# A change to a kernel

A Trainium2 kernel in raw Bass. Each change is traced through the code before it is run; then its result is given, and at the end why.

## The inputs

From the reference program:

~~~python
kernel_name = 'mk_flamingo_gated_d2_seqx_r8_944c7f'
~~~

The reference program's inputs, by name, type and shape:

~~~text
x: float32 [4, 256, 256]
ctx_2048: float32 [4, 256, 256]
mask_BxS2_ik0: int32 [4, 256]
g_xattn: float32 [2]
g_ffn: float32 [2]
L0_xattn_Wq: float32 [256, 256]
L0_xattn_bq: float32 [256]
L0_xattn_Wk: float32 [256, 256]
L0_xattn_bk: float32 [256]
L0_xattn_Wv: float32 [256, 256]
L0_xattn_bv: float32 [256]
L0_xattn_Wo: float32 [256, 256]
L0_xattn_bo: float32 [256]
L0_xattn_ln_gamma: float32 [256]
L0_xattn_ln_beta: float32 [256]
L0_xattn_residual_scale: float32 []
L0_ffn_W1: float32 [7, 256, 256]
L0_ffn_Wg: float32 [7, 256, 256]
L0_ffn_W2: float32 [7, 256, 256]
L0_ffn_Ws1: float32 [256, 256]
L0_ffn_Wsg: float32 [256, 256]
L0_ffn_Ws2: float32 [256, 256]
L0_ffn_gate_w: float32 [256, 7]
L0_ffn_gate_b: float32 [7]
L0_ffn_biases: float32 [7]
L1_xattn_Wi: float32 [768, 16]
L1_xattn_bi: float32 [16]
L1_xattn_Wf: float32 [768, 16]
L1_xattn_bf: float32 [16]
L1_xattn_ln_scale: float32 [256]
L1_ffn_w_gate: float32 [1024, 256]
L1_ffn_w_up: float32 [1024, 256]
L1_ffn_w_down: float32 [256, 1024]
~~~

## The kernel

This version passes the check below. Parts that the changes do not touch are left out, as marked.

~~~python
from contextlib import ExitStack
import numpy as np
import concourse.bass as bass
from concourse import mybir
P = 128
F32, F32R, BF16, U32, I32, F8 = (mybir.dt.float32, mybir.dt.float32r, mybir.dt.bfloat16, mybir.dt.uint32, mybir.dt.int32,
                                 mybir.dt.float8e4)
ALU = mybir.AluOpType
ACT = mybir.ActivationFunctionType
AX = mybir.AxisListType
K_TERM = (0, 0, 0, 1, 1, 1, 2, 2)
Q_TERM = (0, 1, 2, 0, 1, 2, 0, 1)
E50, EM50 = float(np.exp(50.0)), float(np.exp(-50.0))
EXP_BITS = 0x7F800000
FAR = -1e30
# ... lines 16 to 18 left out
        self.engine, self.sem, self.n = engine, sem, 0
    def add(self, instruction):
        instruction.then_inc(self.sem, 1)
        self.n += 1
        return self.n
    def wait(self, n=None):
        self.engine.wait_ge(self.sem, self.n if n is None else n)
# ... lines 26 to 28 left out
PROJECT_BANK = (4, 5, 6, 7, 4, 5, 4, 5)
W_NAMES = ("Wk", "Wq", "Wv", "Wo")
XT_BANK = (4, 4, 4, 4)
def turned_by(*what):
    return 1 + max(TURNS.index(t) for t in what)
# ... lines 34 to 40 stand in the diff
PE_WORK = dict(gate=1, up=1, out=1, score=1, values=1, cell_score=1, cell_values=1, gate_up=1, down=1)
def weave(main, side, keep=False):
    work = [sum(PE_WORK.get(name, 0) for name, _ in (m if isinstance(m, list) else [m])) for m in main]
# ... lines 44 to 54 left out
def step_order(NX):
    st = lambda name, *ix: [(name, i) for i in (ix or (0,))]
    plan = st("key_masks") + st("ln_in", 0) + st("ln_root", 0) + st("turn", 0, 1, 2) + st("bias_turn") + st("project", 0) + st("turn", 3)
    plan += st("ln_out", 0) + st("project", 2) + st("turn", 4, 5) + st("mask_turn") + st("project", 1)
    def attention(g, first=0):
        late = [[], [], [], []]
# ... lines 61 to 82 left out
    rest = [st("values", 4) + st("clamp", 20, 21) + st("values_copy", 4) + st("route_rank", 0), st("clamp", 22, 23) + st("route_weigh", 0)]
# ... lines 84 to 100 left out
    plan += weave(flat([expert(k) for k in range(3)]), rest + attention(6, 4) + attention(7, 4) + attention_end(7))
    plan += st("w_split", 3)
    chain = st("delta_in", 1) + st("delta_root", 1) + st("delta_mid", 1) + st("delta_out", 1) + st("ln_in", 3) + st("ln_root", 3) + st("ln_out", 3)
    plan += weave(expert(3, 0) + expert(4, 1) + expert(5, 2), chain)
# ... lines 105 to 122 stand in the diff
        return [st("cell_values", g) + st("cell_values_copy", g), st("turn3", g) + st("cell_normalise", g)]
    def prepare(n):
        return st("ln_in", 4 + n) + st("ln_root", 4 + n) + st("ln_out", 4 + n) + st("xt", 2 + n) + st("q_high", 2 * n, 2 * n + 1) \
            + st("gate_rows", n) + st("q_split", 2 * n) + st("gate_math", n) + st("q_split", 2 * n + 1)
    def finish(n):
        return st("cell_in", n) + st("cell_mid", n) + st("cell_out", n) + st("ln_in", 6 + n) + st("ln_root", 6 + n) + st("ln_out", 6 + n)
# ... lines 129 to 133 left out
    def stage_d(j):
# ... lines 135 to 140 left out
        part = lambda hf: [] if tile is None else st("gate_up", 2 * tile + hf) + st("product", 2 * tile + hf)
        turn_early = j >= 2 and j - 2 < len(line) and line[j - 2] is not None and line[j - 2][1] is None
        early, late = (now("q_turn", 2), []) if turn_early else ([], now("q_turn", 2))
# ... lines 144 to 151 left out
def flamingo_layers(nc, a, out):
    B, S, D = a["x"].shape
    NT = B * S // P
    KC = D // P
    H = 16
    HD = D // H
    HC = H // KC
# ... lines 159 to 161 left out
    HALF = 512
    NH = B * S // HALF
    TH = HALF // P
    VS = HD + 1
    LN_EPS, CELL_EPS = 1e-5, 1e-6
    with ExitStack() as ctx_:
        place = {}
        def sb(name, shape, dt=F32):
            place[name] = -(-nc.sbuf_base // 32) * 32
            return ctx_.enter_context(nc.sbuf_tensor(name, shape, dt))
# ... lines 172 to 178 left out
        xnT = sb("xnT", [P, KC, NT * P])
# ... lines 180 to 184 left out
        silu_sb = sb("silu_sb", [P, 2, HALF])
        WR = 3
        wexp = sb("wexp", [P, WR, 3, KC, D])
        krep = sb("krep", [P, 2, HC, HALF], BF16)
        qrep = sb("qrep", [P, 2, HC, HALF], BF16)
        parts = sb("parts", [P, 4, 3, HALF], BF16)
        probs = sb("probs", [P, 2, HC, 2 * S])
        vaug = sb("vaug", [P, NT, H * VS + 15])
        pvs = sb("pvs", [P, 2, 512])
# ... lines 194 to 206 left out
        mx_sc = sb("mx_sc", [P, 2, 16])
        mx_top = sb("mx_top", [P, 2, 16])
        mam = sb("mam", [P, 32])
# ... lines 210 to 218 stand in the diff
        bkm = sb("bkm", [P, 2, KC])
        arows = sb("arows", [P, 4, D])
        bv, bo, lng, lnb = (arows[:, q, :] for q in range(4))
        lsc = sb("lsc", [P, D])
# ... lines 223 to 234 left out
        wgi = sb("wgi", [P, 3, KC, 2, H])
        wgate = sb("wgate", [P, 4, 2, 32])
        bif = sb("bif", [P, 2])
        st = sb("st", [P, NT, 6])
# ... lines 239 to 243 left out
        dri = sb("dri", [P, 2, TH])
        lg = sb("lg", [P, 8, TH, NE])
        lgs = sb("lgs", [P, 6, TH])
# ... lines 247 to 255 stand in the diff
        inter = wexpf[:, 1024:3072].rearrange("p (r t) -> p r t", r=2)
        sil2 = wexpf[:, 3072:4096].rearrange("p (r t) -> p r t", r=2)
        q8 = parts[:, 0, 0:2, :].rearrange("p a t -> p (a t)").bitcast(F8).rearrange("p (r t) -> p r t", r=2)
# ... lines 259 to 261 left out
        NQ = NT + NH
        q_half = {0: 0, 4: 1}.get
        q_tile = lambda k: k - 1 if k < 4 else k - 2
        def q_source(k):
# ... lines 266 to 272 stand in the diff
        xnT_r = sb_rounded("xnT_r", [P, KC, NT * P], "xnT")
        wexp_r = sb_rounded("wexp_r", [P, WR, 3, KC, D], "wexp")
# ... lines 275 to 278 left out
        bank = ctx_.enter_context(nc.psum_tensor("bank", [P, 8, 512], F32))
        part_dram = nc.dram_tensor("part_dram", (2, 4, 3, P, HALF), BF16, kind="Internal").ap()
        names = """ctx_loaded0 ctx_loaded1 x_loaded0 x_loaded1 qkb_loaded mask_loaded bv_loaded small_loaded late_loaded router_loaded gate_loaded
            idf_made idb_made vones_made consts_made gscaled tanh_done x_beta
            mask_copied later_made small_turned bias_placed mask_placed
            turned evacuated projected kmask_made key_rows0 key_rows1 query_rows0 query_rows1 v_projected v_placed
            normed xt_turned xt_evacuated ck_stored cq_stored
            scores_done exp_done clamp_done pv_done pv_copied t1_done ctx_normed t2_done t2_copied
# ... lines 287 to 293 stand in the diff
        names += [f"w_loaded{i}" for i in range(4)] + [f"mx_loaded{i}" for i in range(2)]
        names += [f"{n}_loaded{i}" for n in ("wg", "w2") for i in range(WR)]
# ... lines 296 to 298 left out
        tiles = lambda ap: ap.rearrange("b s d -> (b s) d").rearrange("(i p) d -> p i d", p=P)
        rows = lambda ap: ap.rearrange("(c p) d -> p c d", p=P)
        x_dram, ctx_dram, out_dram = tiles(a["x"]), tiles(a["ctx_2048"]), tiles(out)
        def stack_load(eng, dst, slot, which, unit, terms, signal):
            for g in range(8):
                src = part_dram[which, unit, terms[g]].rearrange("(j r) t -> r j t", r=16)
                eng.dma_start(dst[16 * g:16 * g + 16, slot, :, :], src).then_inc(signal, 16)
# ... lines 306 to 314 left out
        def group(g):
            return g // 4, g // 2 % 2, 2 * (g // 4) + g % 2, (g % 2) * S
# ... lines 317 to 334 left out
        def _(sp):
# ... lines 336 to 346 left out
            def load_expert(k, which):
                e = k % (NE + 1)
                for j in which:
                    src = a["L0_ffn_Ws" + "1g2"[j]] if e == 0 else a["L0_ffn_W" + "1g2"[j]][e - 1]
                    signal = s[f"w2_loaded{k % WR}" if j == 2 else f"wg_loaded{k % WR}"]
                    sp.dma_start(wexp[:, k % WR, j, :, :], rows(src)).then_inc(signal, 16)
            def load_mx(i):
# ... lines 354 to 359 left out
                sp.dma_start(dst, src).then_inc(s[f"mx_loaded{i % 2}"], 16)
# ... lines 361 to 364 left out
            def up(w):
                k = w // 2
                if w % 2 == 1 and k + WR < NK:
                    sp.wait_ge(s["b_done"], w + 1)
                    load_expert(k + WR, (0, 1))
            def out(o):
                k = o // 2
                if o % 2 == 1 and k + WR < NK:
                    sp.wait_ge(s["o_done"], o + 1)
                    load_expert(k + WR, (2,))
            def mx_quantise(i):
                if i + 2 < NMX:
                    sp.wait_ge(s["mx_quant"], i + 1)
                    load_mx(i + 2)
            def q_split(u):
# ... lines 380 to 386 stand in the diff
                    sp.wait_ge(s["ck_stored"], 16 * 4)
                    sp.wait_ge(s["scores_done"], 32)
                    for u in range(2):
# ... lines 390 to 396 stand in the diff
                sp.wait_ge(s["x_final"], i + 1)
                sp.dma_start(out_dram[:, i, :], x[:, i, :]).then_inc(s["out_stored"], 16)
            first_experts()
            steps = dict(up=up, out=out, mx_quantise=mx_quantise, q_split=q_split, ln_in=ln_in,
                         cell_values=cell_values, last=last)
# ... lines 402 to 404 left out
            sp.wait_ge(s["out_stored"], 16 * NT)
        @block.gpsimd
        def _(gp):
# ... lines 408 to 410 left out
            gp.affine_select(out=identf[:, :], in_=identf[:, :], compare_op=ALU.not_equal, fill=1.0, base=0,
                             pattern=[[-1, P]], channel_multiplier=1).then_inc(s["idf_made"], 1)
            gp.wait_ge(s["idf_made"], 1)
            gp.tensor_copy(identb[:, :], identf[:, :]).then_inc(s["idb_made"], 1)
# ... lines 415 to 417 left out
            gp.memset(vaug[:, :, :], 1.0).then_inc(s["vones_made"], 1)
# ... lines 419 to 421 left out
            blocks = lambda ap: ap.unsqueeze(2).broadcast_to([P, ap.shape[1], 32])
            def mx_quantise(i):
# ... lines 424 to 431 left out
                gp.tensor_tensor(b3(mq[:, i % 2, :]), b3(y), blocks(mx_sc[:, i % 2, :]), ALU.mult).then_inc(s["mx_quant"], 1)
            def quantise(k):
# ... lines 434 to 446 left out
            gp.wait_ge(s["normed"], NT)
            for i in range(TH):
# ... lines 449 to 469 stand in the diff
            for j, nm in enumerate(("Wi", "Wf")):
                for r in range(3):
                    gp.dma_start(wgi[:, r, :, j, :], a["L1_xattn_" + nm][r * D:(r + 1) * D, :].rearrange("(c p) h -> p c h", p=P)).then_inc(s["gate_loaded"], 16)
            gp.wait_ge(s["evacuated"], len(TURNS))
            gp.wait_ge(s["a_done"], 2)
            for u in range(4):
                n, c = u // 2, u % 2
                src, rest = ctxT[:, c, HALF * n:HALF * n + HALF], mt1
# ... lines 478 to 483 left out
                gp.tensor_tensor(parts[:, u, 2, :], rest, parts[:, u, 1, :], ALU.subtract).then_inc(s["kl1"], 1)
                gp.wait_ge(s["kl1"], u + 1)
                gp.dma_start(part_dram[1, u].rearrange("a p t -> p a t"), parts[:, u, :, :]).then_inc(s["ck_stored"], 16)
            def x_split(n):
# ... lines 488 to 491 left out
                gp.tensor_tensor(x_low[n], xnT[:, :, HALF * n:HALF * n + HALF], x_high[n].bitcast(F32),
                                 ALU.subtract).then_inc(s["x_low_ready"], 1)
            x_split(0)
            gp.wait_ge(s["gate_loaded"], 16 * 14)
            seq.wait()
            for j in range(2):
# ... lines 498 to 505 stand in the diff
            def w_split(k):
                gp.wait_ge(s["w_high_ready"], k - SPLIT_FROM + 1)
                raw = wexp[:, k % WR, 0:2, :, :].rearrange("p j c d -> p (j c d)").rearrange("p (q o) -> p q o", o=P)
                low = wexp_r[:, k % WR, 0:2, :, :].rearrange("p j c d -> p (j c d)").rearrange("p (q o) -> p q o", o=P)
                gp.tensor_tensor(low, raw, w_high[k % 2].bitcast(F32), ALU.subtract).then_inc(s["w_low_ready"], 1)
            def q_split(u):
# ... lines 512 to 514 left out
                gp.wait_ge(s["qh1"], u + 1)
                seq.add(gp.tensor_tensor(mt1, xnT[:, c, HALF * n:HALF * n + HALF], parts[:, u, 0, :], ALU.subtract))
                seq.wait()
# ... lines 518 to 528 stand in the diff
        @block.tensor
        def _(pe):
            read_by = {}
            def claim(b, reader, count):
                if b in read_by:
                    pe.wait_ge(*read_by[b])
                read_by[b] = (s[reader], count)
# ... lines 536 to 540 left out
            def bias_turn(_):
                pe.wait_ge(s["qkb_loaded"], 32)
                claim(7, "bias_placed", 3)
                pe.transpose(bank[:, 7, 0:2 * KC], bias_rows, identf[0:2 * KC, 0:2 * KC]).then_inc(s["small_turned"], 1)
            def mask_turn(_):
                pe.wait_ge(s["mask_copied"], 1)
                claim(7, "mask_placed", 1)
                pe.transpose(bank[:, 7, 0:NT], mask_f, identf[0:NT, 0:NT]).then_inc(s["small_turned"], 1)
            def turn(f):
# ... lines 550 to 554 left out
                if kind == "ctx":
                    n, c = at
                    pe.wait_ge(s[f"ctx_loaded{n}"], 16)
                    blocks = [ctx[:, TH * n + q, P * c:P * c + P] for q in range(4)]
                elif kind == "x":
                    n, c = at
                    pe.wait_ge(s["normed"], normed_by(n))
                    blocks = [tok[:, TH * n + q, P * c:P * c + P] for q in range(4)]
                else:
                    w, = at
                    pe.wait_ge(s[f"w_loaded{w}"], 16)
                    blocks = [wraw[:, w, o, P * c:P * c + P] for c in range(KC) for o in range(KC)]
# ... lines 567 to 569 left out
            def project(u):
# ... lines 571 to 573 left out
                bk = PROJECT_BANK[u]
# ... lines 575 to 588 left out
            def score(u):
                g, jj = u // 4, u % 4
                n, c, b, col = group(g)
                bk = score_bank(u)
# ... lines 593 to 603 left out
            def values(g):
                n, c, b, _ = group(g)
# ... lines 606 to 608 left out
                for half in range(2):
                    for kc in range(2):
                        for q in range(4):
                            j = 4 * half + q
                            h0 = (HC * c + j) * VS
# ... lines 614 to 634 left out
            def wo(w):
                bk = 4 + w % 2
# ... lines 637 to 690 left out
            def out(o):
                k, pair = o // 2, o % 2
# ... lines 693 to 695 left out
                for t in range(2):
                    for m in range(2):
                        col = P * (2 * pair + t)
# ... lines 699 to 708 left out
            def gate_rows(n):
# ... lines 710 to 712 left out
                for kind in range(2):
                    for kk in range(4):
                        for b in (2 * n, 2 * n + 1):
                            src = (xnT if kk < 2 else ctxT)[:, kk % 2, S * b:S * b + S]
                            m = pe.matmul(bank[32 * b:32 * b + 32, 6, S * kind:S * kind + S], wgate[:, kk, kind, :], src,
                                          start=(kk == 0), stop=(kk == 3), skip_group_check=True)
# ... lines 719 to 770 stand in the diff
                claim(7, "h_placed", g + 1)
                turn_heads(pvs[:, g % 2, :], s["t3_done"])
            def q_turn(k):
# ... lines 774 to 778 left out
                if n is not None:
                    bk, reader, count = 6, "xqt_copied", n + 1
                else:
                    bk, reader, count = 6 + q_tile(k) % 2, "it_copied", q_tile(k) + 1
# ... lines 783 to 788 left out
            def gate_up(y):
# ... lines 790 to 797 left out
            def down(i):
                pe.wait_ge(s["it_copied"], i + 1)
                claim(4 + i % 2, "x_final", i + 1)
                for k in range(8):
                    m = pe.matmul(bank[:, 4 + i % 2, 0:D], itT[:, i % 2, k, :], wdT[:, k, :], start=(k == 0), stop=(k == 7))
                m.then_inc(s["dn_done"], 1)
# ... lines 804 to 811 stand in the diff
        @block.scalar
        def _(act):
# ... lines 814 to 817 left out
            def turn(f):
# ... lines 819 to 825 left out
                act.activation(dst, bank[:, TURN_BANK[f], :], ACT.Copy).then_inc(s["evacuated"], 1)
            def bias_turn(_):
                act.wait_ge(s["small_turned"], 1)
                act.wait_ge(s["kmask_made"], 2)
                for parity in range(2):
                    act.activation(bkm[:, parity, :], bank[:, 7, 0:KC], ACT.Copy, scale=kmask[:, parity:parity + 1]).then_inc(s["bias_placed"], 1)
                act.activation(bqk[:, :, :].rearrange("p j c -> p (j c)"), bank[:, 7, 0:2 * KC], ACT.Copy).then_inc(s["bias_placed"], 1)
            def project(u):
# ... lines 834 to 839 left out
                if u % 2 == 1:
                    act.activation(qrows[:, c, HALF * n:HALF * n + HALF], bank[:, PROJECT_BANK[u], :], ACT.Identity,
                                   bias=bqk[:, 1, c:c + 1]).then_inc(s["query_rows1"], 1)
                    return
                for parity in range(2):
                    act.activation(krows[:, parity, c, HALF * n:HALF * n + HALF], bank[:, PROJECT_BANK[u], :], ACT.Identity,
                                   bias=bkm[:, parity, c:c + 1], scale=kmask[:, parity:parity + 1]).then_inc(s[f"key_rows{c}"], 1)
# ... lines 847 to 849 left out
            def score(u):
                g, jj = u // 4, u % 4
                bk = score_bank(u)
# ... lines 853 to 857 left out
                act.activation(score_probs(u), bank[:, bk:bk + 2, :], ACT.Exp,
                               scale=1.0 / float(np.sqrt(HD))).then_inc(s["exp_done"], 1)
            def w_split(k):
# ... lines 861 to 867 left out
            def x_split(n):
# ... lines 869 to 881 left out
            def turn2_copy(g):
                n, c, b, _ = group(g)
                act.wait_ge(s["t2_done"], g + 1)
                act.activation(xnT[:, c, S * b:S * b + S], bank[:, 7, 0:S], ACT.Copy).then_inc(s["t2_copied"], 1)
            def xt(u):
                for c in range(KC):
                    act.wait_ge(s["xt_turned"], 2 * u + c + 1)
                    act.activation(xnT[:, c, HALF * (u % 2):HALF * (u % 2) + HALF], bank[:, XT_BANK[u] + c, :],
                                   ACT.Copy).then_inc(s["xt_evacuated"], 1)
            def route(n):
                act.wait_ge(s["rexp_in"], n + 1)
                act.activation(lg[:, 1, :, :], lg[:, 0, :, :], ACT.Exp).then_inc(s["rexp_out"], 1)
            def gate(w):
# ... lines 895 to 898 left out
                act.activation(silu_sb[:, w % 2, :], bank[:, 0, :], ACT.Silu if direct else ACT.Tanh, scale=1.0 if direct else 0.5).then_inc(s["sigmoid_done"], 1)
            def mx_turn(i):
                act.wait_ge(s["mx_turned"], i + 1)
                if i == 0:
                    act.wait_ge(s["ctx_v_placed"], NT)
# ... lines 904 to 907 left out
                else:
                    r, half = (i - 8) // 2, i % 2
                    dst = wdT[:, 4 * half:4 * half + 4, P * r:P * r + P]
                    src = src.rearrange("p (k o) -> p k o", k=4)
                act.activation(dst, src, ACT.Copy).then_inc(s["mx_evac"], 1)
            def q_high(u):
# ... lines 914 to 916 left out
                act.activation(parts[:, u, 0, :], xnT[:, c, HALF * n:HALF * n + HALF], ACT.Copy).then_inc(s["qh1"], 1)
            def gate_rows(n):
                r = slice(64 * n, 64 * n + 64)
                act.wait_ge(s["gate_z"], n + 1)
                k = seq.add(act.activation(gtmp[r, 5, :], gtmp[r, 5, :], ACT.Exp, scale=-1.0))
                seq.wait(k)
# ... lines 923 to 946 stand in the diff
                               ACT.Square).then_inc(s["h_squared"], 1)
            def q_turn(k):
                act.wait_ge(s["q_turned"], k + 1)
                n = q_half(k)
                if n is not None:
                    act.activation(xqT[:, :, HALF * n:HALF * n + HALF], bank[:, 6, :].bitcast(BF16).rearrange("p (c t) -> p c t", c=2),
                                   ACT.Copy).then_inc(s["xqt_copied"], 1)
# ... lines 954 to 957 left out
                act.activation(itT[:, i % 2, :, :].rearrange("p k t -> p (k t)"), bank[:, 6 + i % 2, :].bitcast(BF16),
                               ACT.Copy).then_inc(s["it_copied"], 1)
            def gate_up(y):
# ... lines 961 to 964 left out
            steps = dict(turn=turn, project=project, tanh=tanh, score=score, values_copy=values_copy, turn2_copy=turn2_copy,
                         bias_turn=bias_turn, cell_values_copy=cell_values_copy, w_split=w_split, x_split=x_split, xt=xt, route=route,
                         gate=gate, mx_turn=mx_turn, q_high=q_high, gate_rows=gate_rows, gate_math=gate_math,
                         turn_gates=turn_gates, cell_exponent=cell_exponent, cell_in=cell_in, q_turn=q_turn, gate_up=gate_up)
# ... lines 969 to 972 left out
        def _(v):
# ... lines 974 to 1176 left out
            def accumulate(o):
                k, pair = o // 2, o % 2
# ... lines 1179 to 1187 left out
            blocks = lambda ap: ap.unsqueeze(2).broadcast_to([P, ap.shape[1], 32])
# ... lines 1189 to 1193 left out
            def mx_quantise(i):
# ... lines 1195 to 1204 left out
            def mx_grids(i):
# ... lines 1206 to 1212 left out
            def q_split(u):
# ... lines 1214 to 1221 left out
                v.tensor_tensor(parts[:, u, 2, :], mt2, parts[:, u, 1, :], ALU.subtract).then_inc(s["q_split0"], 1)
            def gate_rows(n):
                r = slice(64 * n, 64 * n + 64)
                row = lambda q: gtmp[r, q, :]
                v.wait_ge(s["gates_done"], n + 1)
# ... lines 1227 to 1230 left out
                v.scalar_tensor_tensor(row(5), row(0), -1.0, row(0), ALU.mult, ALU.max).then_inc(s["gate_z"], 1)
            def gate_math(n):
                r = slice(64 * n, 64 * n + 64)
                row = lambda q: gtmp[r, q, :]
                v.wait_ge(s["gate_abs"], n + 1)
# ... lines 1236 to 1267 stand in the diff
                v.wait_ge(s["ge_copied"], n + 1)
                v.wait_ge(s["xt_turned"], 4 + 2 * n + 2)
# ... lines 1270 to 1276 stand in the diff
                seq.add(v.tensor_scalar(r2(0), r2(0), CELL_EPS, None, ALU.add))
                seq.wait()
                seq.add(v.reciprocal(rsum[:, 1, :], rsum[:, 0, :]))
                seq.wait()
                dst = tok[:, 2 * b:2 * b + 2, P * c:P * c + P].rearrange("p t (h v) -> p t h v", v=HD)
                v.tensor_tensor(dst, t[:, :, :, 0:HD], r2(1).unsqueeze(3).broadcast_to([P, 2, HC, HD]), ALU.mult).then_inc(s["h_placed"], 1)
            def cell_in(n):
# ... lines 1284 to 1289 left out
                v.tensor_tensor(h3, h3, hstat[:, 1, n, :].unsqueeze(2).broadcast_to([P, 64, HD]), ALU.subtract).then_inc(s["h_centred"], 1)
# ... lines 1291 to 1306 left out
            def quantise(k):
# ... lines 1308 to 1327 left out
                if k == NQ - 1:
                    v.wait_ge(s["q_rounded"], k + 1)
                    v.wait_ge(s["q_turned"], k - 1)
                    v.tensor_tensor(b3(q_out[:, b, :]), b3(q8[:, b, :]), blocks(bl[:, b, 3, :]), ALU.mult).then_inc(s["last_q_ready"], 1)
# ... lines 1332 to 1336 left out
            def last(i):
                v.wait_ge(s["dn_done"], i + 1)
                v.scalar_tensor_tensor(x[:, i, :], bank[:, 4 + i % 2, 0:D], tg[:, 3:4], x[:, i, :], ALU.mult, ALU.add).then_inc(s["x_final"], 1)
# ... lines 1340 to 1346 stand in the diff
                if name in steps:
                    steps[name](i)
# ... lines 1349 to 1367 left out
~~~

## The check

Each version is built for the chip and then run in the instruction-level simulator with its race detector on. The run must end, and the outputs must be finite and agree with the reference within bounds. A version can fail by a data race, a semaphore race, a deadlock, NaN or inf, wrong values, a read of memory that it has not written, or a refusal by the build. The simulator fills memory that was never written with NaN and refuses most reads of bytes that still belong to an earlier tile.

## Change 1, to the kernel above

~~~diff
--- before.py
+++ after.py
@@ -34,7 +34,7 @@
 def score_bank(u):
     return 2 * (u % 2) if u < 24 else 4
 def cell_bank(w):
-    return (4, 5) if w < 32 else (w % 3, 3 + w % 3)
+    return (4, 5) if w < 16 else (w % 3, 3 + w % 3)
 SPLIT_FROM = 3
 SILU_STEPS = (3, 4, 5, 6, 7, 8, 14, 15)
 tanh_steps = lambda w: sum(v // 2 not in SILU_STEPS for v in range(w + 1))
@@ -105,18 +105,20 @@
     plan += weave(expert(6, 3), st("xt", 1) + st("route", 1)) + st("x_split", 1) + weave(expert(7, 4), st("route_rank", 1) + st("route_weigh", 1))
     def cells(g, first=0):
         units = []
-        for j in range(8):
-            w = 8 * g + j
+        for j in range(4):
+            w = 4 * g + j
             u = st("cell_score", w)
-            if w % 32 == 0:
+            if w % 16 == 0:
                 u = st("cell_exponent", w) + u
-            if w % 32 < 31:
+            if w % 16 < 15:
                 u = u + st("cell_exponent", w + 1)
             if g > first:
-                if j == 2:
+                if j == 1:
                     u = st("cell_values", g - 1) + u + st("cell_values_copy", g - 1)
-                if j == 5:
+                if j == 3:
                     u = st("turn3", g - 1) + u + st("cell_normalise", g - 1)
+            if g % 4 == 0:
+                u = [[], st("spread", g // 4), st("state", g // 2), st("state", g // 2 + 1)][j] + u
             units.append(u)
         return units
     def cells_end(g):
@@ -210,9 +212,11 @@
         bl = sb("bl", [P, 2, 4, 32])
         identf = sb("identf", [P, P])
         identb = sb("identb", [P, P], BF16)
-        tri = sb("tri", [P, 2, P], BF16)
-        sel = sb("sel", [96, H], BF16)
-        dexp = sb("dexp", [P, 2, 384])
+        tri = sb("tri", [P, P], BF16)
+        sel = sb("sel", [96, 2, H], BF16)
+        dexp = sb("dexp", [P, 2, 512])
+        state_sb = lambda b: probs[:, b % 2, 0:4, S:S + P]
+        qstate = probs[:, :, 4:6, S:S + P]
         later = sb("later", [P, NE, NE])
         bqk = sb("bqk", [P, 2, KC])
         kmask = sb("kmask", [P, 2])
@@ -247,9 +251,12 @@
         cmp_ = sb("cmp_", [P, 2, TH, NE, NE])
         cw = sb("cw", [P, NT, NE + 1])
         gtmp = sb("gtmp", [P, 6, S])
-        npart = sb("npart", [P, 3, S], BF16)
-        mb = sb("mb", [96, B, S], BF16)
-        geT = sb("geT", [P, NH, 2, 2, 64])
+        npart = pvs[:, :, :].rearrange("p a t -> p (a t)").bitcast(BF16)[:, 0:6 * S].rearrange("p (q t) -> p q t", q=3)
+        kdecay = cmp_[:, :, :, :, :].rearrange("p a t e f -> p (a t e f)")[:, 0:D]
+        head_rows = arows[:, 3, :].rearrange("p (c t) -> p c t", c=KC)
+        head_cols, last_max = wgi[:, 0, 0, 0, :], wgi[:, 1, 0, 0, 0:1]
+        mb = sb("mb", [96, B, 2 * S], BF16)
+        geT = sb("geT", [P, NH, 3, 64])
         hstat = arows[:, :, :].rearrange("p a t -> p (a t)")[:, 0:6 * NH * 64].rearrange("p (q n h) -> p q n h", q=6, n=NH)
         wexpf = wexp[:, :, :, :, :].rearrange("p w j c d -> p (w j c d)")
         xqT = wexpf[:, 0:1024].bitcast(BF16).rearrange("p (c t) -> p c t", c=KC)
@@ -266,7 +273,7 @@
             if q_half(k) is None:
                 return inter[:, q_tile(k) % 2, :]
             return tok[:, TH * q_half(k):TH * q_half(k) + TH, :].rearrange("p t d -> p (t d)")
-        dexp_slot = lambda w: dexp[:, w % 2, :] if w < 32 or w % 4 < 2 else silu_sb[:, w % 2, 0:384]
+        dexp_slot = lambda w: dexp[:, w % 2, :] if w < 16 or w % 4 < 2 else silu_sb[:, w % 2, :]
         probs_r = sb_rounded("probs_r", [P, 2, HC, 2 * S], "probs")
         tok_r = sb_rounded("tok_r", [P, NT, D], "tok")
         parts_r = sb_rounded("parts_r", [P, KC, HALF], "parts")
@@ -287,7 +294,8 @@
             wo_done wo_biased
             logits_done logits_read rexp_in rexp_out a_done b_done w_high_ready w_low_ready x_high_ready x_low_ready sigmoid_done silu_ready h_ready o_done x2_acc
             mx_quant mx_turned mx_evac kl1 qh1 q_split0 q_split1 ctx_v_placed
-            gates_done gate_z gate_abs gate_rows_ready em_in em_out ge_turned ge_copied mb_ready
+            gates_done gate_z gate_abs em_in em_out ge_turned ge_copied mb_ready
+            decay_in decay_out decay_spread qstate_ready keys_ready state_done state_ready
             e_done d_done qk_done c_done pvc_done pvc_copied t3_done h_placed h_centred h_squared h_scaled
             mx_scaled q_rounded q_ready last_q_ready q_turned xqt_copied gu_done sil_done inter_ready it_copied dn_done x_final out_stored
             v_seq a_seq g_seq""".split()
@@ -380,7 +388,7 @@
                 sp.wait_ge(s[f"q_split{u % 2}"], u // 2 + 1)
                 store_parts(sp, 0, u, "cq_stored", u + 1)
                 if u >= 2:
-                    sp.wait_ge(s["qk_done"], 16 * (u - 1))
+                    sp.wait_ge(s["qk_done"], 8 * (u - 1))
                 stack_load(sp, qrep, u % 2, 0, u, Q_TERM, s[f"q_stacked{u}"])
             def ln_in(k):
                 if k == 4:
@@ -390,7 +398,7 @@
                         stack_load(sp, krep, u, 1, u, K_TERM, s[f"k_stacked{u}"])
             def cell_values(g):
                 if g in (1, 3):
-                    sp.wait_ge(s["qk_done"], 8 * (g + 1))
+                    sp.wait_ge(s["qk_done"], 4 * (g + 1))
                     u = (g + 3) // 2
                     stack_load(sp, krep, u % 2, 1, u, K_TERM, s[f"k_stacked{u}"])
             def last(i):
@@ -449,21 +457,29 @@
                 gp.tensor_tensor(x[:, i, :], x[:, i, :], lnb[:, :], ALU.add).then_inc(s["x_beta"], 1)
             for i in range(TH, NT):
                 gp.tensor_tensor(x[:, i, :], x[:, i, :], lnb[:, :], ALU.add).then_inc(s["x_beta"], 1)
-            m = seq.add(gp.memset(tri[:, :, :], 0.0))
+            m = seq.add(gp.memset(tri[:, :], 0.0))
             seq.wait(m)
-            seq.add(gp.affine_select(out=tri[:, :, :], in_=tri[:, :, :], compare_op=ALU.is_ge, fill=FAR, base=0,
-                                     pattern=[[0, 2], [1, P]], channel_multiplier=-1))
+            seq.add(gp.affine_select(out=tri[:, :], in_=tri[:, :], compare_op=ALU.is_ge, fill=FAR, base=0,
+                                     pattern=[[1, P]], channel_multiplier=-1))
             m = seq.add(gp.memset(later[:, :, :], 1.0))
             seq.wait(m)
             gp.affine_select(out=later[:, :, :], in_=later[:, :, :], compare_op=ALU.is_gt, fill=0.0, base=0,
                              pattern=[[1, NE], [-1, NE]], channel_multiplier=0).then_inc(s["later_made"], 1)
-            m = seq.add(gp.memset(sel[:, :], 0.0))
-            seq.wait(m)
+            seq.add(gp.memset(sel[:, :, :], 0.0))
+            gp.wait_ge(s["x_beta"], NT)
+            seq.add(gp.memset(head_rows, 0.0))
+            seq.wait()
             for q in range(3):
-                seq.add(gp.affine_select(out=sel[32 * q:32 * q + 32, :], in_=sel[32 * q:32 * q + 32, :],
-                                         compare_op=ALU.not_equal, fill=1.0, base=0, pattern=[[-1, H]],
-                                         channel_multiplier=1))
-                seq.wait()
+                for sign in range(2):
+                    row = sel[32 * q:32 * q + 32, sign, :]
+                    seq.add(gp.affine_select(out=row, in_=row, compare_op=ALU.not_equal, fill=1.0 - 2.0 * sign, base=0,
+                                             pattern=[[-1, H]], channel_multiplier=1))
+            for b in range(B):
+                for c in range(KC):
+                    row = head_rows[32 * b:32 * b + 32, c, :].rearrange("p (h d) -> p h d", d=HD)
+                    seq.add(gp.affine_select(out=row, in_=row, compare_op=ALU.not_equal, fill=1.0, base=-HC * c,
+                                             pattern=[[-1, HC], [0, HD]], channel_multiplier=1))
+            seq.wait()
             for b in range(B):
                 for j, nm in enumerate(("bi", "bf")):
                     gp.dma_start(bif[32 * b:32 * b + H, j:j + 1], a["L1_xattn_" + nm].rearrange("(h o) -> h o", o=1)).then_inc(s["gate_loaded"], 16)
@@ -498,8 +514,20 @@
                 seq.add(gp.tensor_copy(wgate[:, 0:2, j, 0:H], wgi[:, 0, :, j, :]))
                 seq.add(gp.tensor_tensor(wgate[:, 2:4, j, 0:H], wgi[:, 1, :, j, :], wgi[:, 2, :, j, :], ALU.add))
             seq.wait()
+            seq.add(gp.memset(head_cols, 1.0 / float(np.sqrt(HD))))
+            seq.wait()
+            own = head_cols.rearrange("p (c h) -> p c h", c=KC)
+            seq.add(gp.affine_select(out=own, in_=own, compare_op=ALU.is_ge, fill=0.0, base=0,
+                                     pattern=[[0, KC], [-HD, HC]], channel_multiplier=1))
+            seq.wait()
+            seq.add(gp.affine_select(out=own, in_=own, compare_op=ALU.is_ge, fill=0.0, base=HD - 1,
+                                     pattern=[[0, KC], [HD, HC]], channel_multiplier=-1))
+            seq.wait()
             gp.memset(done_word[:, :], 0.0).then_inc(s["consts_made"], 1)
             gp.wait_ge(s["pv_done"], 8)
+            for b in range(2):
+                seq.add(gp.memset(state_sb(b), 0.0))
+            seq.wait()
             for i in range(NT):
                 gp.tensor_scalar(vaug[:, i, 0:H * VS].rearrange("p (h v) -> p h v", v=VS)[:, :, 0:HD],
                                  ctx[:, i, :].rearrange("p (h v) -> p h v", v=HD), 1.0, 1.0, ALU.mult, ALU.mult).then_inc(s["ctx_v_placed"], 1)
@@ -518,11 +546,20 @@
                 seq.add(gp.tensor_scalar(parts[:, u, 1, :], mt1, 1.0, 1.0, ALU.mult, ALU.mult))
                 seq.wait()
                 gp.tensor_tensor(parts[:, u, 2, :], mt1, parts[:, u, 1, :], ALU.subtract).then_inc(s["q_split1"], 1)
+            def state(b):
+                n = b // 2
+                gp.wait_ge(s["ge_copied"], n + 1)
+                if b >= 1:
+                    gp.wait_ge(s["state_done"], b)
+                keys = vaug[:, 2 * b, 0:H * VS].rearrange("p (h v) -> p h v", v=VS)[:, :, 0:HD]
+                decay = geT[:, n, 2, 32 * (b % 2):32 * (b % 2) + H]
+                gp.tensor_tensor(kdecay.rearrange("p (h d) -> p h d", d=HD), keys, decay.unsqueeze(2).broadcast_to([P, H, HD]),
+                                 ALU.mult).then_inc(s["keys_ready"], 1)
             def cell_in(n):
                 gp.wait_ge(s["h_centred"], n + 1)
                 gp.tensor_tensor(pvs[:, :, :].rearrange("p a (u d) -> p (a u) d", d=D), tok[:, TH * n:TH * n + TH, :],
                                  lsc[:, :].unsqueeze(1).broadcast_to([P, TH, D]), ALU.mult).then_inc(s["h_scaled"], 1)
-            steps = dict(w_split=w_split, x_split=x_split, mx_quantise=mx_quantise, q_split=q_split, cell_in=cell_in, quantise=quantise)
+            steps = dict(w_split=w_split, x_split=x_split, mx_quantise=mx_quantise, q_split=q_split, state=state, cell_in=cell_in, quantise=quantise)
             for name, i in plan:
                 if name in steps and (name, i) != ("x_split", 0):
                     steps[name](i)
@@ -719,52 +756,80 @@
                 m.then_inc(s["gates_done"], 1)
             def turn_gates(n):
                 pe.wait_ge(s["em_out"], n + 1)
-                pe.wait_ge(s["gate_rows_ready"], n + 1)
+                pe.wait_ge(s["decay_out"], 2 * (n + 1))
                 claim(7, "ge_copied", n + 1)
                 r = slice(64 * n, 64 * n + 64)
-                for q, row in enumerate((2, 5)):
-                    for ch in range(2):
-                        m = pe.transpose(bank[:, 7, 128 * q + 64 * ch:128 * q + 64 * ch + 64],
-                                         gtmp[r, row, P * ch:P * ch + P], identf[r, r])
+                for q, (row, ch) in enumerate(((5, 0), (5, 1), (4, 0))):
+                    m = pe.transpose(bank[:, 7, 64 * q:64 * q + 64], gtmp[r, row, P * ch:P * ch + P], identf[r, r])
                 m.then_inc(s["ge_turned"], 1)
+            def spread(n):
+                pe.wait_ge(s["decay_out"], 2 * (n + 1))
+                claim(6, "qstate_ready", n + 1)
+                for c in range(KC):
+                    for b in (2 * n, 2 * n + 1):
+                        at = P * (2 * c + b % 2)
+                        m = pe.matmul(bank[:, 6, at:at + P], head_rows[32 * b:32 * b + 32, c, :], gtmp[32 * b:32 * b + 32, 4, P:2 * P],
+                                      start=True, stop=True)
+                m.then_inc(s["decay_spread"], 1)
+            def state(b):
+                pe.wait_ge(s["keys_ready"], b + 1)
+                claim(7, "state_ready", b + 1)
+                w = HC * VS
+                for c in range(KC):
+                    m = pe.matmul(bank[:, 7, w * c:w * c + w], kdecay[:, P * c:P * c + P], vaug[:, 2 * b, w * c:w * c + w],
+                                  start=True, stop=True)
+                m.then_inc(s["state_done"], 1)
             def cell_exponent(w):
-                g, j = w // 8, w % 8
+                g, j = w // 4, 2 * (w % 4)
                 n, c, b, _ = group(g)
                 bk = cell_bank(w)[0]
-                claim(bk, "d_done", 2 * (w + 1))
+                claim(bk, "d_done", w + 1)
                 pe.wait_ge(s["mb_ready"], 3 * 2 * (n + 1))
-                hot = sel[:, HC * c + j:HC * c + j + 1].broadcast_to([96, P])
-                pe.matmul(bank[:, bk, :].rearrange("p (a t) -> p a t", a=2)[:, :, 0:P], identb[:, :], tri[:, :, :],
+                pe.matmul(bank[:, bk, :].rearrange("p (a t) -> p a t", a=4), identb[:, :], tri[:, :].unsqueeze(1).broadcast_to([P, 4, P]),
                           start=True, stop=False, skip_group_check=True)
-                pe.matmul(bank[:, bk, 0:S], hot, mb[:, b, :], start=False, stop=False, skip_group_check=True)
-                pe.matmul(bank[:, bk, S:384], hot, mb[:, b, P:S], start=False, stop=True,
-                          skip_group_check=True).then_inc(s["e_done"], 1)
+                h = HC * c + j
+                for q in range(2):
+                    pe.matmul(bank[:, bk, S * q:S * q + S], sel[:, 0, h + q:h + q + 1].broadcast_to([96, P]), mb[:, b, 0:S],
+                              start=False, stop=False, skip_group_check=True)
+                for a in range(2):
+                    m = pe.matmul(bank[:, bk, :].rearrange("p (q t) -> p q t", q=2)[:, :, P * a:P * a + P],
+                                  mb[:, b, S + P * a:S + P * a + P], sel[:, 1, h:h + 2].unsqueeze(2).broadcast_to([96, 2, P]),
+                                  start=False, stop=(a == 1), skip_group_check=True)
+                m.then_inc(s["e_done"], 1)
             def cell_score(w):
-                g, j = w // 8, w % 8
+                g, j = w // 4, 2 * (w % 4)
                 n, c, b, col = group(g)
                 bk = cell_bank(w)[1]
                 claim(bk, "c_done", w + 1)
                 pe.wait_ge(s[f"k_stacked{g // 2}"], 128)
                 pe.wait_ge(s[f"q_stacked{g // 2}"], 128)
                 slot = (g // 2) % 2
-                pe.matmul(bank[:, bk, 0:S], krep[:, slot, j, col:col + P], qrep[:, slot, j, col:col + S], start=True, stop=True)
-                pe.matmul(bank[:, bk, S:384], krep[:, slot, j, col + P:col + S], qrep[:, slot, j, col + P:col + S],
-                          start=True, stop=True).then_inc(s["qk_done"], 1)
+                for q in range(2):
+                    for a in range(2):
+                        at = slice(col + P * a, col + P * a + P)
+                        m = pe.matmul(bank[:, bk, S * q + P * a:S * q + P * a + P], krep[:, slot, j + q, at], qrep[:, slot, j + q, at],
+                                      start=True, stop=True)
+                m.then_inc(s["qk_done"], 1)
             def cell_values(g):
                 n, c, b, _ = group(g)
-                pe.wait_ge(s["c_done"], 8 * (g + 1))
+                pe.wait_ge(s["c_done"], 4 * (g + 1))
+                pe.wait_ge(s["qstate_ready"], n + 1)
+                pe.wait_ge(s["state_ready"], b + 1)
                 if g == 0:
                     pe.wait_ge(s["ctx_v_placed"], NT)
                 claim(6, "pvc_copied", g + 1)
+                for half in range(2):
+                    late = S * half + P
+                    pe.matmul(bank[:, 6, late:late + P], state_sb(b)[:, 2 * c + half, :],
+                              qstate[:, c, b % 2, :], start=True, stop=False, skip_group_check=True)
                 for half in range(2):
                     for kc in range(2):
                         for q in range(4):
                             j = 4 * half + q
                             h0 = (HC * c + j) * VS
-                            m = pe.matmul(bank[32 * q:32 * q + 32, 6, S * half + P * kc:S * half + S],
-                                          vaug[:, 2 * b + kc, h0:h0 + 32],
-                                          probs[:, g % 2, j, S * kc:S * kc + S - P * kc],
-                                          start=(kc == 0), stop=(kc == 1), skip_group_check=True)
+                            m = pe.matmul(bank[32 * q:32 * q + 32, 6, S * half + P * kc:S * half + P * kc + P],
+                                          vaug[:, 2 * b + kc, h0:h0 + 32], probs[:, g % 2, j, P * kc:P * kc + P],
+                                          start=(kc == 0), stop=True, skip_group_check=True)
                 m.then_inc(s["pvc_done"], 1)
             def turn3(g):
                 pe.wait_ge(s["pvc_copied"], g + 1)
@@ -804,8 +869,8 @@
             warm_up()
             steps = dict(bias_turn=bias_turn, mask_turn=mask_turn, turn=turn, project=project, v_project=v_project, score=score, values=values, turn1=turn1, turn2=turn2,
                          wo=wo, xt=xt, route=route, gate=gate, up=up, out=out, mx_turn=mx_turn, gate_rows=gate_rows,
-                         turn_gates=turn_gates, cell_exponent=cell_exponent, cell_score=cell_score, cell_values=cell_values,
-                         turn3=turn3, q_turn=q_turn, gate_up=gate_up, down=down)
+                         turn_gates=turn_gates, spread=spread, state=state, cell_exponent=cell_exponent, cell_score=cell_score,
+                         cell_values=cell_values, turn3=turn3, q_turn=q_turn, gate_up=gate_up, down=down)
             for name, i in plan:
                 if name in steps:
                     steps[name](i)
@@ -923,24 +988,20 @@
                 act.activation(gtmp[r, 5, :], gtmp[r, 5, :], ACT.Ln, bias=1.0).then_inc(s["gate_abs"], 1)
             def gate_math(n):
                 r = slice(64 * n, 64 * n + 64)
+                act.wait_ge(s["decay_in"], n + 1)
+                act.activation(gtmp[r, 4, 0:P], gtmp[r, 1, 0:P], ACT.Exp, scale=-1.0, bias=gtmp[r, 0, P - 1:P]).then_inc(s["decay_out"], 1)
+                act.activation(gtmp[r, 4, P:S], gtmp[r, 0, P:S], ACT.Exp, bias=last_max[r, :]).then_inc(s["decay_out"], 1)
                 act.wait_ge(s["em_in"], n + 1)
-                act.activation(gtmp[r, 5, :], gtmp[r, 1, :], ACT.Exp, scale=-1.0).then_inc(s["em_out"], 1)
+                act.activation(gtmp[r, 5, :], gtmp[r, 2, :], ACT.Exp, scale=-1.0).then_inc(s["em_out"], 1)
             def turn_gates(n):
                 act.wait_ge(s["ge_turned"], n + 1)
-                act.activation(geT[:, n, :, :, :].rearrange("p a c r -> p (a c r)"), bank[:, 7, 0:256], ACT.Copy).then_inc(s["ge_copied"], 1)
+                act.activation(geT[:, n, :, :].rearrange("p q r -> p (q r)"), bank[:, 7, 0:192], ACT.Copy).then_inc(s["ge_copied"], 1)
             def cell_exponent(w):
-                g, j = w // 8, w % 8
-                n, c, b, _ = group(g)
                 bk = cell_bank(w)[0]
                 act.wait_ge(s["e_done"], w + 1)
-                act.wait_ge(s["ge_copied"], n + 1)
                 if w >= 2:
-                    act.wait_ge(s["c_done"], w - 1 if w < 36 else w - 3)
-                row = 32 * (b % 2) + HC * c + j
-                act.activation(dexp_slot(w)[:, 0:S], bank[:, bk, 0:S], ACT.Exp,
-                               bias=geT[:, n, 0, 0, row:row + 1]).then_inc(s["d_done"], 1)
-                act.activation(dexp_slot(w)[:, S:384], bank[:, bk, S:384], ACT.Exp,
-                               bias=geT[:, n, 0, 1, row:row + 1]).then_inc(s["d_done"], 1)
+                    act.wait_ge(s["c_done"], w - 1 if w < 20 else w - 3)
+                act.activation(dexp_slot(w), bank[:, bk, :], ACT.Exp).then_inc(s["d_done"], 1)
             def cell_in(n):
                 act.wait_ge(s["h_centred"], n + 1)
                 act.activation(mt[:, :, :].rearrange("p a t -> p (a t)"), tok[:, TH * n:TH * n + TH, :].rearrange("p t d -> p (t d)"),
@@ -1236,32 +1297,50 @@
                 seq.wait()
                 seq.add(v.tensor_tensor_scan(row(3), row(4), row(5), 0.0, ALU.add, ALU.subtract))
                 seq.wait()
-                seq.add(v.tensor_tensor(row(2), row(1), row(3), ALU.subtract))
-                seq.wait()
-                v.tensor_tensor_scan(row(0), row(2), row(2), -3.0e38, ALU.max, ALU.max).then_inc(s["gate_rows_ready"], 1)
-                v.wait_ge(s["gate_rows_ready"], n + 1)
-                v.tensor_tensor(row(1), row(3), row(0), ALU.add).then_inc(s["em_in"], 1)
-                seq.add(v.tensor_scalar(npart[r, 0, :], row(0), -1.0, None, ALU.mult))
-                seq.wait()
-                seq.add(v.scalar_tensor_tensor(row(4), row(0), -1.0, npart[r, 0, :], ALU.mult, ALU.subtract))
-                seq.wait()
-                seq.add(v.tensor_copy(npart[r, 1, :], row(4)))
-                seq.wait()
-                seq.add(v.tensor_tensor(npart[r, 2, :], row(4), npart[r, 1, :], ALU.subtract))
+                seq.add(v.tensor_tensor(row(1), row(3), row(1), ALU.subtract))
+                seq.wait()
+                seq.add(v.tensor_tensor_scan(row(0), row(1), row(1), 3.0e38, ALU.min, ALU.min))
+                seq.wait()
+                v.tensor_scalar(last_max[r, :], gtmp[r, 0, P - 1:P], -1.0, None, ALU.mult).then_inc(s["decay_in"], 1)
+                v.tensor_tensor(row(2), row(3), row(0), ALU.subtract).then_inc(s["em_in"], 1)
+                both = gtmp[r, 0:2, :].rearrange("p a t -> p (a t)")
+                rest = dexp[r, 0, :]
+                seq.add(v.tensor_copy(npart[r, 0, :], both))
+                seq.wait()
+                seq.add(v.tensor_tensor(rest, both, npart[r, 0, :], ALU.subtract))
+                seq.wait()
+                seq.add(v.tensor_copy(npart[r, 1, :], rest))
+                seq.wait()
+                seq.add(v.tensor_tensor(npart[r, 2, :], rest, npart[r, 1, :], ALU.subtract))
                 seq.wait()
                 for q in range(3):
                     for b in (2 * n, 2 * n + 1):
                         v.tensor_copy(mb[32 * q:32 * q + 32, b, :], npart[32 * b:32 * b + 32, q, :]).then_inc(s["mb_ready"], 1)
+            def spread(n):
+                v.wait_ge(s["decay_spread"], n + 1)
+                if n == 1:
+                    v.wait_ge(s["pvc_done"], 4)
+                queries = xnT[:, :, HALF * n:HALF * n + HALF].rearrange("p c (b t) -> p c b t", b=2)[:, :, :, P:S]
+                v.tensor_tensor(qstate, queries, bank[:, 6, :].rearrange("p (c b t) -> p c b t", c=KC, b=2),
+                                ALU.mult).then_inc(s["qstate_ready"], 1)
+            def state(b):
+                v.wait_ge(s["state_done"], b + 1)
+                if b >= 2:
+                    v.wait_ge(s["pvc_done"], 4)
+                blocks = bank[:, 7, 0:H * VS].rearrange("p (r h v) -> p r h v", r=4, v=VS)
+                own = head_cols.rearrange("p (r h) -> p r h", r=4).unsqueeze(3).broadcast_to([P, 4, 4, VS])
+                v.tensor_tensor(state_sb(b).rearrange("p r (h v) -> p r h v", v=32)[:, :, :, 0:VS], blocks, own, ALU.mult).then_inc(s["state_ready"], 1)
             def cell_score(w):
-                g, j = w // 8, w % 8
+                g, j = w // 4, 2 * (w % 4)
                 v.wait_ge(s["qk_done"], w + 1)
-                v.wait_ge(s["d_done"], 2 * (w + 1))
+                v.wait_ge(s["d_done"], w + 1)
                 if w == 0:
                     v.wait_ge(s["pv_done"], 8)
                 if g >= 2 and j == 0:
                     v.wait_ge(s["pvc_done"], g - 1)
-                v.scalar_tensor_tensor(probs[:, g % 2, j, 0:384], bank[:, cell_bank(w)[1], 0:384], 1.0 / float(np.sqrt(HD)),
-                                       dexp_slot(w), ALU.mult, ALU.mult).then_inc(s["c_done"], 1)
+                pair = lambda ap: ap.rearrange("p (q t) -> p q t", q=2)
+                v.scalar_tensor_tensor(probs[:, g % 2, j:j + 2, 0:S], pair(bank[:, cell_bank(w)[1], :]), 1.0 / float(np.sqrt(HD)),
+                                       pair(dexp_slot(w)), ALU.mult, ALU.mult).then_inc(s["c_done"], 1)
             def cell_normalise(g):
                 n, c, b, _ = group(g)
                 v.wait_ge(s["t3_done"], g + 1)
@@ -1270,7 +1349,7 @@
                 t = bank[:, 7, :].rearrange("p (t h v) -> p t h v", t=2, v=32)
                 row = 32 * (b % 2) + HC * c
                 r2 = lambda q: rsum[:, q, :].rearrange("p (t h) -> p t h", t=2)
-                seq.add(v.scalar_tensor_tensor(r2(0), t[:, :, :, HD], -1.0, geT[:, n, 1, :, row:row + HC], ALU.mult, ALU.max))
+                seq.add(v.scalar_tensor_tensor(r2(0), t[:, :, :, HD], -1.0, geT[:, n, 0:2, row:row + HC], ALU.mult, ALU.max))
                 seq.wait()
                 seq.add(v.tensor_tensor(r2(0), t[:, :, :, HD], r2(0), ALU.max))
                 seq.wait()
@@ -1340,7 +1419,7 @@
             steps = dict(key_masks=key_masks, mask_turn=mask_turn, ln_in=ln_in, ln_root=ln_root, ln_out=ln_out, project=project,
                          v_project=v_project, tanh=tanh, clamp=clamp, normalise=normalise, wo=wo, delta_in=delta_in, delta_root=delta_root,
                          delta_mid=delta_mid, delta_out=delta_out, route=route, route_rank=route_rank, route_weigh=route_weigh, up=up, accumulate=accumulate, mx_quantise=mx_quantise, mx_grids=mx_grids,
-                         q_split=q_split, gate_rows=gate_rows, gate_math=gate_math, cell_score=cell_score,
+                         q_split=q_split, gate_rows=gate_rows, gate_math=gate_math, spread=spread, state=state, cell_score=cell_score,
                          cell_normalise=cell_normalise, cell_in=cell_in, cell_mid=cell_mid, cell_out=cell_out,
                          quantise=quantise, product=product, last=last)
             for name, i in plan:
~~~

### Trace

1. Inventory, in diff order.
- `cell_bank` threshold 32 to 16. `cells` makes 4 units per group and inserts `spread` and `state`.
- `tri`, `sel`, `dexp` are reshaped. `state_sb` and `qstate` are views of `probs`.
- `npart` moves to `pvs`, `kdecay` to `cmp_`, `head_rows` to `arows[:, 3]`, `head_cols`/`last_max` to `wgi`. `mb` and `geT` change shape.
- `dexp_slot`, new semaphores, SP thresholds on `qk_done`.
- Pool constants, memsets of `state_sb`, and `state`.
- PE `turn_gates`, `spread`, `state`, `cell_exponent`, `cell_score`, `cell_values`.
- ACT `gate_math`, `turn_gates`, `cell_exponent`.
- VectorE `gate_math`, `spread`, `state`, `cell_score`, `cell_normalise`.

2. Counts. Eight groups of four units give w = 0..31. `qk_done`, `e_done`, `d_done` and `c_done` rise once per w. The SP wait for u=2 is 8, which is groups 0 and 1. `cell_values(1)` waits for 4*2 = 8 and `cell_values(3)` for 16. `c_done` for group g reaches 4*(g+1). All agree.

3. Are the `dexp` slots reused safely? w=14 uses slot 0 and waits for `c_done` 13, the reader of w=12. w=16 waits 15, the reader of w=14. w=18 goes to `silu_sb` slot 0. w=20 returns to `dexp` slot 0 and waits 17, exactly w=16's reader. Closed for the exponent stream.

4. `rest = dexp[r, 0, :]` in `gate_math`: can ACT's exponent write it too soon? PE `cell_exponent` waits for `mb_ready` 6*(n+1), and those increments follow the last use of `rest`. So w=0 and w=16 cannot start before that. `prepare(1)` needs the second half of x. Its exact place against `cell_score(15)` and `turn3(3)` is in left-out plan lines; no fault follows from the printed ones.

5. Mathematics of the gates. row(1) = F - i, row(0) is its running minimum, row(2) = F - row(0), so `exp(-row(2))` is the wanted floor. Key decay is exp(-row1 + row0[127]) and query decay is exp(row0 - row0[127]), with `last_max` = -row0[127]. Both are at most 1 for their chunks. ACT waits for `decay_in`, and VectorE's scan over row(4) was awaited before ACT writes it. Sound.

6. `cell_exponent(0)`: bank 4, one start=True matmul covers all 512 columns with the mask. Then `sel` plane 0 adds row0[t] in columns 0:256 and 256:512. `mb[:, b, S+P*a...]` against -1 adds -row1[s] in columns 0:128 plus 256:384, then 128:256 plus 384:512. No later start=True touches the bank, so every addition lands. Correct.

7. State memory. `state_sb(b)` is `probs[:, b%2, 0:4, 256:384]`, `qstate` is `probs[:, :, 4:6, 256:384]`, and `cell_score` now writes only columns 0:256. Pool zeroes `state_sb` after `pv_done` 8, so pad columns 17:32 of every head are written. `state(b)` on VectorE writes 17 of every 32 columns after `keys_ready`, which follows those memsets on Pool and whose chain passes through PE. `kdecay` reuse waits for `state_done` b. `head_cols` is built after the `wgi` reads are awaited. No unwritten read.

8. PE `state(b)`: bank 7, outputs 0:136 and 136:272, 16 heads of 17. `(r h v)` with r=4, h=4 matches index 2*c+half. The mask selects p-16h in 0..15. Pool touches no PSUM; VectorE reads one PSUM operand. Legal. The second start=True clears bits of the first output, but nothing accumulates there afterwards.

9. Does `spread(1)` wait in a circle? VectorE waits for `pvc_done` 4, and PE's next use of bank 6 waits for `qstate_ready` 2. A circle forms only if `cell_values(3)` follows `spread(1)`, which is `cells(4)` with first=0. `cells` has a `first` argument and `cells_end` exists, but the call is left out. Nothing is concluded.

10. `cell_values(0)`, bank 6, does the state term survive? The first writes are
`pe.matmul(bank[:, 6, late:late + P], ... start=True, stop=False ...)` for half 0 (late=128) and half 1 (late=384). The PSUM page of the Trainium skill states that a first_mm matmul clears the written-bits over the whole 2 KiB bank on every quadrant it writes, leaving the data. Half 0 sets bits in 128:256 on all four quadrants. Half 1's start=True clears them and sets 384:512.

11. Then half=0, kc=0, q=0 runs with `start=(kc == 0)` into partitions 0:32, columns 0:128. It clears all bits of bank 6 in quadrant 0, those of 384:512 included. q=1..3 do the same in their quadrants. Half=0, kc=1 has start=False into 128:256, where the bit is clear, so it overwrites the state product.

12. Half 1: kc=0, q=0..3 write 256:384 with start=True and clear the bits again. kc=1 at 384:512 finds clear bits and overwrites. Both late blocks now hold only the within-chunk sum.

13. Did anything else supply the first chunk's keys to late queries? Before, the kc=0 matmul spanned `S*half:S*half+S` with `probs` columns 0:256. Now it spans 128 columns, and `cell_score` computes only the two diagonal blocks. The state product is the sole carrier. The old pattern was safe because kc=1 of a half followed its own kc=0 before the next start. The new pattern places two accumulation groups around later starts.

14. Trace to the output: for tokens 128..255 of each batch the numerator and the HD column (the denominator) lack keys 0..127. `cell_normalise` takes the larger of its magnitude and exp(-m), so values stay finite. Normalisation gives a different head output, which flows through `cell_in` to x. No error is raised on the chip for this.

15. Remaining: `cell_normalise` reads `geT[:, n, 0:2, row:row+8]`, matching the transposed blocks 0 and 1. Space changes by 1024-1536+2048-512-256+32 = 800 bytes per partition. The total cannot be formed.

16. Weighing: the bit clearing in bank 6 happens on every schedule, since PE writes land in issue order. The possible circle of step 9 and the aliasing of step 4 rest on left-out lines. The forecast is finite but wrong values in the second half of each sequence.

Verdict before the run: it gives wrong values (chance of passing: 22 in 100).

### Result

The version failed with a data race.

~~~text
PsumBankConflict: PSUM bank conflict (core 0): PE WRITE(bank) and the earlier PE WRITE(bank) both use PSUM bank 6, partitions 0-31, and nothing orders them: the earlier instruction is PE instruction #820 and engine PE is only synchronized with PE instructions through #804. PSUM collision: two Tensor Engine matmuls from different row tiles (stationary operands at SBUF partitions 0 and 32, tiling mode 32x128) write the same PSUM bank quadrant (partitions 0-127 and 0-127) without ordering. The PE array runs different row tiles of one tiling mode concurrently; on trn2 this is NRT error 1004 (PSUM_COLLISION) at 4 or more fp32 columns per matmul and silently wrong sums at 1-2 columns.
Prior Instruction I-1878 :  PE Matmult wait:S[gate_z]>=1 out=[dt.float32@bank_set+3072:[[4096, 128], [1, 128]]] in=[dt.float32@gtmp_set+1152:[[1536, 32], [1, 128]], dt.float32@arows_set+768:[[1024, 32], [1, 128]]] start_tensor_calc=True stop_tensor_calc=True tile_size=(32, 128) tile_position=(0, 0) 
Current Instruction I-1879 :  PE Matmult out=[dt.float32@bank_set+3200:[[4096, 128], [1, 128]]] in=[dt.float32@gtmp_set+50304:[[1536, 32], [1, 128]], dt.float32@arows_set+33536:[[1024, 32], [1, 128]]] start_tensor_calc=True stop_tensor_calc=True tile_size=(32, 128) tile_position=(32, 0) 
~~~

## Trying a fix

The message names the first two matmuls of `spread(0)`. Both write bank 6 on all partitions. Their stationary operands `head_rows[32 * b:32 * b + 32, c, :]` start at partitions 0 and 32, so they are row tiles (0, 0) and (32, 0). The new loop alternates `b` with no wait between them. `spread(1)` repeats it at partitions 64 and 96. The two `c` matmuls of one `b` share a row tile, so making `b` the outer loop leaves one boundary, and an increment on the first tile's last matmul with a PE wait orders it. VectorE must then count 2 per `spread`. Separate banks would need a claim on another bank. Steps 10 to 12 hold as well: later starts in `cell_values` clear the state product's bits, so with both state matmuls issued first, as here, only the first matmul may start.

~~~diff
--- before.py
+++ after.py
@@ -766,10 +766,12 @@
                 pe.wait_ge(s["decay_out"], 2 * (n + 1))
                 claim(6, "qstate_ready", n + 1)
-                for c in range(KC):
-                    for b in (2 * n, 2 * n + 1):
+                for b in (2 * n, 2 * n + 1):
+                    if b % 2 == 1:
+                        pe.wait_ge(s["decay_spread"], 2 * n + 1)
+                    for c in range(KC):
                         at = P * (2 * c + b % 2)
                         m = pe.matmul(bank[:, 6, at:at + P], head_rows[32 * b:32 * b + 32, c, :], gtmp[32 * b:32 * b + 32, 4, P:2 * P],
                                       start=True, stop=True)
-                m.then_inc(s["decay_spread"], 1)
+                    m.then_inc(s["decay_spread"], 1)
             def state(b):
                 pe.wait_ge(s["keys_ready"], b + 1)
@@ -822,5 +824,5 @@
                     late = S * half + P
                     pe.matmul(bank[:, 6, late:late + P], state_sb(b)[:, 2 * c + half, :],
-                              qstate[:, c, b % 2, :], start=True, stop=False, skip_group_check=True)
+                              qstate[:, c, b % 2, :], start=(half == 0), stop=False, skip_group_check=True)
                 for half in range(2):
                     for kc in range(2):
@@ -830,5 +832,5 @@
                             m = pe.matmul(bank[32 * q:32 * q + 32, 6, S * half + P * kc:S * half + P * kc + P],
                                           vaug[:, 2 * b + kc, h0:h0 + 32], probs[:, g % 2, j, P * kc:P * kc + P],
-                                          start=(kc == 0), stop=True, skip_group_check=True)
+                                          start=False, stop=True, skip_group_check=True)
                 m.then_inc(s["pvc_done"], 1)
             def turn3(g):
@@ -1318,5 +1320,5 @@
                         v.tensor_copy(mb[32 * q:32 * q + 32, b, :], npart[32 * b:32 * b + 32, q, :]).then_inc(s["mb_ready"], 1)
             def spread(n):
-                v.wait_ge(s["decay_spread"], n + 1)
+                v.wait_ge(s["decay_spread"], 2 * (n + 1))
                 if n == 1:
                     v.wait_ge(s["pvc_done"], 4)
~~~

The PE wait separates row tiles 0 and 32, and likewise 64 and 96; the counts become 1, 2, 3, 4 and VectorE waits for 2 and 4. In `cell_values` the first state matmul clears all four quadrants, each block's first write overwrites, and the two late blocks add. No space changes. The remaining risks are the possible circle of step 9 and the reuse of `pvs` and `dexp`, which rest on left-out plan lines. Chance of passing: 71 in 100.

The patched version deadlocked.

~~~text
DeadlockException: Deadlock detected!
simulate(): machine quiescent with 8 timeline(s) still parked — deadlock:
  Core 0: PE waits for PL, PL waits for DVE, DVE waits for PE.
  Core 0: PE is stuck at I-1933 (EventSemaphore, just before kernel.py:781): keys_ready (Sem184) is 1 and must be >= 2. PL I-528 (TensorTensor, kernel.py:556) would add 1, but comes 5 instructions after I-520, where PL is stuck; 2 more instructions would add to it.
  Core 0: PL is stuck at I-520 (TensorTensor, kernel.py:434): mx_scaled (Sem198) is 8 and must be >= 9. DVE I-4644 (TensorScalarPtr, kernel.py:1275) would add 1, but comes 5 instructions after I-4635, where DVE is stuck; 3 more instructions would add to it.
[cut]
~~~

### A second try, on top of the first

The run shows the first fault gone and another that it hid: `spread` now passes. The message, cut before DVE's wait, parks PE at `keys_ready` 1 of 2, in `state(1)`. PL would add that in its `state(1)`, but stands at a TensorTensor needing `mx_scaled` 9, likely in `mx_quantise(8)`. DVE would add it 5 instructions beyond its own stop. Likely that increment lies in `mx_grids`, which the plan puts after `state(1)`, while DVE waits in `state(1)` for `state_done` 2. The change's inserted units thus close the circle. One repair lets the keys of `state(1)` precede Pool's quantising. Pool can make both keys of a pair at the even step, waiting for `state_done` between them. Moving plan units would shift all engines around left-out lines. The same edit covers `state(3)`.

~~~diff
--- before.py
+++ after.py
@@ -547,13 +547,16 @@
                 seq.wait()
                 gp.tensor_tensor(parts[:, u, 2, :], mt1, parts[:, u, 1, :], ALU.subtract).then_inc(s["q_split1"], 1)
-            def state(b):
-                n = b // 2
+            def state(first):
+                if first % 2 == 1:
+                    return
+                n = first // 2
                 gp.wait_ge(s["ge_copied"], n + 1)
-                if b >= 1:
-                    gp.wait_ge(s["state_done"], b)
-                keys = vaug[:, 2 * b, 0:H * VS].rearrange("p (h v) -> p h v", v=VS)[:, :, 0:HD]
-                decay = geT[:, n, 2, 32 * (b % 2):32 * (b % 2) + H]
-                gp.tensor_tensor(kdecay.rearrange("p (h d) -> p h d", d=HD), keys, decay.unsqueeze(2).broadcast_to([P, H, HD]),
-                                 ALU.mult).then_inc(s["keys_ready"], 1)
+                for b in (first, first + 1):
+                    if b >= 1:
+                        gp.wait_ge(s["state_done"], b)
+                    keys = vaug[:, 2 * b, 0:H * VS].rearrange("p (h v) -> p h v", v=VS)[:, :, 0:HD]
+                    decay = geT[:, n, 2, 32 * (b % 2):32 * (b % 2) + H]
+                    gp.tensor_tensor(kdecay.rearrange("p (h d) -> p h d", d=HD), keys, decay.unsqueeze(2).broadcast_to([P, H, HD]),
+                                     ALU.mult).then_inc(s["keys_ready"], 1)
             def cell_in(n):
                 gp.wait_ge(s["h_centred"], n + 1)
~~~

Pool raises `keys_ready` to 2 before it reaches the quantising step, needing only PE's `state(0)`, which this run passed. PE and then DVE can leave `state(1)`. The wait for `state_done` still guards `kdecay`, and the counts stay at four. The pair 2 and 3 depends on left-out plan lines, as do the `pvc_done` waits of `spread(1)` and `state(2)`. The cut message leaves DVE's exact stop inferred, and later races in `pvs` or `dexp` may still show. Chance of passing: 66 in 100.

The patched version passed the check.

The check passed, so the `spread` collision and the deadlock are gone; the patched version was not run on a chip. It cures both. It gives up the overlap of `spread`'s two row tiles, and Pool holds its later work for `state_done`. The `cell_values` hunk, never run alone, is not proven. The account of the deadlock rests on left-out plan lines, and VectorE's own stop is inferred, since the message is cut before it.

## Why change 1 failed

The deciding rule is in the Trainium skill's PSUM page: different row tiles may not access one bank at the same time, and software must order them. Queue order is not enough. Before the change `spread` did not exist, and the `turn_gates` transposes share the row tile of slice `r`. A chip would be harmed: the page measured the collision error at 4 or more fp32 columns, and these matmuls write 128.

The second fault is a circle of waits. Each engine runs its steps in plan order and stops at a wait, so a wait on another engine's later step closes a circle if that step needs this engine's later work. Pool's quantising likely waits for a VectorE step placed after `state(1)`; that was harmless until the change put a Pool step, `state`, between them for PE and VectorE to wait on. The version that makes both keys at the even step passed, which bears this out.

The trace in hindsight. No step visited the matmuls of `spread`. Step 9 looked only at its waits, although step 1 listed it. The slice `32 * b:32 * b + 32` with `at = P * (2 * c + b % 2)` inside one bank showed two row tiles in bank 6. Step 16's "PE writes land in issue order" is true of the bit clearing in `cell_values`, whose matmuls all contract over 128 partitions, but it does not make `spread` safe.

Steps 10 to 13 described a different fault, in `cell_values`. Their reasoning agrees with the page's rule on written-bits and is likely right, but no run showed it: the first two stopped at other faults, and the patched version no longer has it. There only the first state matmul starts, and the later ones overwrite clear bits or accumulate. The ranking put that value fault first, while the collision comes earlier in the run.

No step followed Pool's `state` against the quantising steps of the plan; the lines that place them are left out. Step 9's circle did not occur in the patched version, which leaves its `pvc_done` wait alone.

To carry over. When a change adds matmuls or transposes contracting over fewer than 128 partitions, list each one's row tile and output bank; two row tiles of one tiling mode that write one bank and quadrant, even at disjoint columns, need a real wait or an explicit drain between them, or another placement, such as separate banks. When it adds a step to an engine's plan that others wait on, check what that engine waits for in the steps before it.
